# A change to a kernel

A Trainium2 kernel in raw Bass. Each change is traced through the code before it is run; then its result is given, and at the end why.

## The inputs

From the reference program:

~~~python
kernel_name = 'mk_seq_postln_d2_jaxref_r4_0bd434'
~~~

The reference program's inputs, by name, type and shape:

~~~text
L0_attn_x: float32 [2, 2048, 256]
L0_attn_W_in: float32 [1024, 256]
L0_attn_W_conv: float32 [512, 1, 4]
L0_attn_W_xproj: float32 [48, 512]
L0_attn_W_dt: float32 [512, 16]
L0_attn_b_dt: float32 [512]
L0_attn_A_log: float32 [512, 16]
L0_attn_D: float32 [512]
L0_attn_W_out: float32 [256, 512]
L0_ffn_W_in: float32 [2040, 256]
L0_ffn_b_in: float32 [2040]
L0_ffn_W_out: float32 [256, 2040]
L1_attn_Wq: float32 [256, 1024]
L1_attn_Wk: float32 [256, 256]
L1_attn_Wv: float32 [256, 256]
L1_attn_Wo: float32 [1024, 256]
L1_ffn_gate_w: float32 [64, 256]
L1_ffn_w_gate: float32 [64, 192, 256]
L1_ffn_w_up: float32 [64, 192, 256]
L1_ffn_w_down: float32 [64, 256, 192]
~~~

## The kernel

This version passes the check below. Parts that the changes do not touch are left out, as marked.

~~~python
from contextlib import ExitStack
import itertools
import math
import concourse.bass as bass
from concourse import mybir
from concourse.alu_op_type import AluOpType as ALU
ACT = mybir.ActivationFunctionType
F32 = mybir.dt.float32
F32R = mybir.dt.float32r
BF16 = mybir.dt.bfloat16
P = 128
BATCH, LENGTH, DM = 2, 2048, 256
TOKENS = BATCH * LENGTH
# ... lines 14 to 16 left out
    def __init__(self, sem, per=1, ahead=0):
        self.sem, self.per, self.ahead = sem, per, ahead
    def credit(self, eng):
        eng.sem_inc(self.sem, self.ahead * self.per)
    def at(self, rnd, k=None):
        return (rnd + self.ahead) * self.per + (self.per if k is None else k)
class Front:
    def __init__(self, nc, room, shapes, signals, ahead=0):
        self.buf, self.sig, at = {}, {}, 0
# ... lines 26 to 32 left out
        for name, per in signals.items():
            self.sig[name] = Tally(nc.alloc_semaphore(name), per, ahead)
    def sems(self):
        return [t.sem for t in self.sig.values()]
def mamba(nc, x_T, W_inT, conv_w, W_xprojT, W_dtT, b_dt, A_log, D_skip, sel_bc, ident, y_scr, tree_front, W_outT):
# ... lines 38 to 40 left out
    CHUNKS = TOKENS // TC
# ... lines 42 to 70 left out
    with ExitStack() as ctx:
        def sb(name, shape, dt=F32):
            return ctx.enter_context(nc.sbuf_tensor(name, shape, dt))
        def pb(name, shape):
            return ctx.enter_context(nc.psum_tensor(name, shape, F32))
        def tally(name, per=1, ahead=0):
            sems.append(nc.alloc_semaphore(name))
            return Tally(sems[-1], per, ahead)
# ... lines 79 to 87 left out
        idn = sb("idn1", [P, P])
# ... lines 89 to 96 left out
        sp = sb("sp", [P, DH, TC])
# ... lines 98 to 129 left out
        high_done = tally("high_done")
# ... lines 131 to 162 left out
        block = ctx.enter_context(nc.Block())
        @block.sync
        def _(sp_eng):
            def load(sem, *pairs):
                for dst, src in pairs:
                    with nc.allow_non_contiguous_dma(reason="small vectors, once"):
                        sp_eng.dma_start(dst, src).then_inc(sem, 16)
# ... lines 170 to 199 left out
        def _(pe):
# ... lines 201 to 229 left out
            def spread_c(q):
                c, _, n = parts_of(q)
# ... lines 232 to 240 left out
            def skip_input(q):
                c, hv, _ = parts_of(q)
# ... lines 243 to 303 left out
        def _(act):
# ... lines 305 to 315 left out
            def evac_dt(k, d):
                act.wait_ge(front_ps.sem, use_of("dt", k, d) + 1)
                nc.scalar.activation(delta[:, k % 2, d, :], bank("dt", k, d), ACT.Identity,
                                     bias=dt_bias[:, d:d + 1]).then_inc(front_ev.sem, 1)
# ... lines 320 to 358 left out
            def decay(s):
# ... lines 360 to 367 left out
                nc.scalar.activation(ps_a[:, s % RING, :], delta[:, c % 2, d, :], ACT.Exp,
                                     scale=neg_a[:, d, n:n + 1]).then_inc(dA_ready.sem, 1)
# ... lines 370 to 374 left out
            def carry(q):
                _, hv, n = parts_of(q)
# ... lines 377 to 454 left out
        def _(pool):
# ... lines 456 to 513 left out
        def _(dve):
# ... lines 515 to 599 left out
EPS = 1e-5
NT = TOKENS // P
# ... lines 602 to 607 left out
    sp.dma_start(front.buf["idn"], ident).then_inc(done.sem, 16)
def tree_ffn(nc, y_scr, x_rows, F_in, F_bias, F_out, up_paths, up_rights, x2_rows, x2_T, front, qkv_front, Wqk, Wv):
# ... lines 610 to 615 left out
    y_view = y_scr.rearrange("(d p) t -> p d t", p=P)
# ... lines 617 to 631 left out
    yt, w_out, idn = (front.buf[name] for name in ("yt", "w_out", "idn"))
    front_ld = front.sig["tree_front"]
    with ExitStack() as ctx:
        def sb(name, shape, dt=F32):
            return ctx.enter_context(nc.sbuf_tensor(name, shape, dt))
        def pb(name, shape):
            return ctx.enter_context(nc.psum_tensor(name, shape, F32))
        def tally(name, per=1, ahead=0):
            sems.append(nc.alloc_semaphore(name))
            return Tally(sems[-1], per, ahead)
# ... lines 642 to 663 left out
        nhalf = sb("nhalf2", [P, 1])
        eps_sb = sb("eps2", [P, 1])
# ... lines 666 to 672 left out
        in_ld = [tally("in_ld0", 32), tally("in_ld1", 32)]
# ... lines 674 to 677 left out
        nh_set = tally("nh_set")
# ... lines 679 to 706 left out
        block = ctx.enter_context(nc.Block())
        @block.sync
        def _(sp):
# ... lines 710 to 756 left out
        def _(pe):
# ... lines 758 to 840 left out
        def _(act):
# ... lines 842 to 851 left out
            def gate(g, a):
                n = STEPS * g + a
                for part in range(2):
# ... lines 855 to 857 left out
                    nc.scalar.activation(acts[:, n % 2, part, :], ps_l[:, part, :], ACT.Silu,
                                         bias=f_bias[:, a, part:part + 1]).then_inc(silu_done.sem, 1)
# ... lines 860 to 876 left out
        def _(pool):
            def inv_std(g, j, aggr, add, pw, mv, rstd, slots):
                n = tile_no(g, j) % slots
                pool.wait_ge(aggr.sem, aggr.at(g, j + 1))
                nc.gpsimd.tensor_tensor(rstd[:, n, :], mv[:, n, 1:2], eps_sb[:, :], ALU.add).then_inc(add.sem, 1)
                pool.wait_ge(add.sem, add.at(g, j + 1))
                nc.gpsimd.tensor_tensor(rstd[:, n, :], rstd[:, n, :], nhalf[:, :], ALU.pow).then_inc(pw.sem, 1)
            def first(g, j):
                inv_std(g, j, aggr1, add1, pow1, mv1, rstd1, TILES)
            def second(g, j):
                inv_std(g, j, aggr2, add2, pow2, mv2, rstd2, 2)
            nc.gpsimd.memset(nhalf[:, :], -0.5).then_inc(nh_set.sem, 1)
            nc.gpsimd.memset(eps_sb[:, :], EPS).then_inc(nh_set.sem, 1)
            pool.wait_ge(nh_set.sem, 2)
            for j in range(TILES):
                first(0, j)
            for p in range(-1, GROUPS):
                for j in range(TILES):
                    g, last = before_tile(p, j)
                    if g >= 0:
                        second(g, last)
                    if phase_x1(p) is not None:
                        first(p + 2, j)
            second(GROUPS - 1, TILES - 1)
        @block.vector
        def _(dve):
            def moments(g, j, stats, mv, r, n, stat, aggr):
                nc.vector.bn_stats(stats[:, n, :], r).then_inc(stat.sem, 1)
                dve.wait_ge(stat.sem, stat.at(g, j + 1))
                nc.vector.bn_aggr(mv[:, n, :], stats[:, n, :]).then_inc(aggr.sem, 1)
# ... lines 907 to 982 left out
HEADS, KV, HD = 16, 4, 64
# ... lines 984 to 994 left out
def qkv(nc, x2_T, rope_t, q_scr, k_scr, v_scr, front, attn_front):
    TC = 512
    CHUNKS = TOKENS // TC
    PAIRS = KV + 1
# ... lines 999 to 1004 left out
    with ExitStack() as ctx:
        def sb(name, shape, dt=F32):
            return ctx.enter_context(nc.sbuf_tensor(name, shape, dt))
        def pb(name, shape):
            return ctx.enter_context(nc.psum_tensor(name, shape, F32))
        def tally(name, per=1, ahead=0):
            sems.append(nc.alloc_semaphore(name))
            return Tally(sems[-1], per, ahead)
# ... lines 1013 to 1030 left out
        block = ctx.enter_context(nc.Block())
        @block.sync
        def _(sp):
# ... lines 1034 to 1039 left out
            with sp.Fori(0, CHUNKS // 2) as i:
                ahead = [sp.snap(((2 * i + s + 2) % CHUNKS) * TC) for s in range(2)]
# ... lines 1042 to 1064 left out
        def _(pe):
            pe.wait_ge(weights.sem, weights.at(0))
            with pe.Fori(0, CHUNKS // 2) as i:
                for s in range(2):
                    c = 2 * i + s
                    pe.wait_ge(xt_ld[s].sem, 16 * (i + 1))
                    for p in range(PAIRS):
                        slot = (s * PAIRS + p) % 2
                        if p == KV:
                            pe.wait_ge(scaled.sem, 1)
                        pe.wait_ge(odd_done.sem, odd_done.at(c, p - 1))
                        for eo in range(2):
                            for k in range(KD):
                                last = nc.tensor.matmul(ps_qk[:, slot, eo, :], w_qk[:, k, 2 * p + eo, :], xt[:, s, k, :],
                                                        start=k == 0, stop=k == KD - 1)
                        last.then_inc(qk_ps.sem, 1)
                    pe.wait_ge(v_ev.sem, v_ev.at(c - 1))
                    for n in range(PER):
                        for k in range(KD):
                            last = nc.tensor.matmul(ps_v[:, n, :], xt[:, s, k, n * P:(n + 1) * P], w_v[:, k, :],
                                                    start=k == 0, stop=k == KD - 1)
                    last.then_inc(v_ps.sem, 1)
        @block.scalar
        def _(act):
            v_ev.credit(act)
            act.wait_ge(weights.sem, weights.at(0))
            nc.scalar.activation(w_qk[:, :, 2 * KV:, :], w_qk[:, :, 2 * KV:, :], ACT.Copy, scale=float(HD ** -0.5)).then_inc(scaled.sem, 1)
            with act.Fori(0, CHUNKS // 2) as i:
                for s in range(2):
                    c = 2 * i + s
                    act.wait_ge(v_ps.sem, v_ps.at(c))
                    act.wait_ge(v_out[s].sem, v_out[s].at(i - 1))
                    nc.scalar.activation(v_sb[:, s, :, :], ps_v[:, :, :], ACT.Copy).then_inc(v_ev.sem, 1)
        @block.vector
        def _(dve):
            odd_done.credit(dve)
            dve.wait_ge(rope_first[0].sem, 16)
            with dve.Fori(0, CHUNKS // 2) as i:
                pos = [dve.snap(((2 * i + s) % (CHUNKS // 2)) * TC) for s in range(2)]
                dve.wait_ge(rope_later.sem, rope_later.at(i % 2 - 1))
                for s in range(2):
                    c = 2 * i + s
                    dve.wait_ge(rope_first[s].sem, 16)
                    for p in range(PAIRS):
                        slot = (s * PAIRS + p) % 2
                        dve.wait_ge(qk_ps.sem, qk_ps.at(c, p + 1))
                        for eo, dst, done in ((0, even, even_done), (1, odd, odd_done)):
                            nc.vector.tensor_tensor(dst[:, slot, :, :],
                                                    ps_qk[:, slot, eo:eo + 1, :].to_broadcast((P, 2, TC)),
                                                    rope[:, 1 - eo:3 - eo, bass.ds(pos[s], TC)],
                                                    ALU.mult).then_inc(done.sem, 1)
                        dve.wait_ge(even_done.sem, even_done.at(c, p + 1))
                        dve.wait_ge(odd_done.sem, odd_done.at(c, p + 1))
                        dve.wait_ge(qk_out[p].sem, qk_out[p].at(c - 1))
                        nc.vector.tensor_tensor(rot[:, p, :, :], even[:, slot, :, :], odd[:, slot, :, :],
                                                ALU.add).then_inc(rot_done.sem, 1)
    nc.clear_and_free_semaphores(sems)
    nc.all_engine_barrier()
QUEUE = (3, 0, 2, 1)
# ... lines 1124 to 1127 left out
def load_keys(sp, front, k_scr, first):
    for half in range(2):
        for eo in range(2):
            rows = slice(half * HD + eo * (HD // 2), half * HD + (eo + 1) * (HD // 2))
# ... lines 1132 to 1136 left out
def load_queries(sp, front, q_scr, first, j):
    for half in range(2):
        for eo in range(2):
            rows = slice(half * HD + eo * (HD // 2), half * HD + (eo + 1) * (HD // 2))
# ... lines 1141 to 1148 left out
def attention(nc, q_scr, k_scr, v_scr, ident, causal, attn, xs, front, route_front, Wo):
    BAND = 4
    QT = LENGTH // P
    BANDS = QT // BAND
# ... lines 1153 to 1156 left out
    CHUNKS = [[(s, j, c) for s in unit for j in range(BAND) for c in range(s + 1)] for unit in UNITS]
# ... lines 1158 to 1165 left out
    SLOTS = 4
# ... lines 1167 to 1172 left out
    NHEADS = BATCH * HEADS
    HALF = HD // 2
# ... lines 1175 to 1194 left out
    with ExitStack() as ctx:
        def sb(name, shape, dt=F32):
            return ctx.enter_context(nc.sbuf_tensor(name, shape, dt))
        def pb(name, shape):
            return ctx.enter_context(nc.psum_tensor(name, shape, F32))
        def tally(name, per=1, ahead=0):
            sems.append(nc.alloc_semaphore(name))
            return Tally(sems[-1], per, ahead)
        idn = sb("idn3", [P, P])
# ... lines 1204 to 1249 left out
        o_out = [tally("o_out%d" % s, 16, 1) for s in range(BANDS)]
# ... lines 1251 to 1256 left out
        block = ctx.enter_context(nc.Block())
        @block.sync
        def _(sp):
# ... lines 1260 to 1265 left out
            with sp.Fori(0, NGROUPS) as g:
# ... lines 1267 to 1282 left out
                with sp.Fori(0, GROUP) as j4:
                    hx = sp.snap(g * GROUP + j4)
                    nxt = sp.snap((hx + 1) % NHEADS)
# ... lines 1286 to 1307 left out
        def _(pe):
# ... lines 1309 to 1360 left out
            with pe.Fori(0, NHEADS) as hx:
                group = pe.snap(hx // GROUP)
                slot = pe.snap(group % 2)
# ... lines 1364 to 1388 left out
        def _(pool):
# ... lines 1390 to 1392 left out
            def keys(g):
                after(k_ld.sem, k_ld.at(g))
                slot = bass.ds(g % 2, 1)
# ... lines 1396 to 1407 left out
            def queries(hx, n):
                j, low = QUEUE[n], slice(HD, P)
# ... lines 1410 to 1443 left out
        def _(act):
# ... lines 1445 to 1457 left out
            def high(hx, k, g):
# ... lines 1459 to 1491 left out
        def _(dve):
# ... lines 1493 to 1509 left out
            def low(hx, k, g):
# ... lines 1511 to 1539 left out
            with dve.Fori(0, NHEADS) as hx:
                for k in range(NU):
                    def ahead(v):
# ... lines 1543 to 1565 left out
EXPERTS, TOPK, FF = 64, 8, 192
VMAX = TOKENS * TOPK
# ... lines 1568 to 1584 left out
    sp.dma_start(front.buf["idn"], ident).then_inc(done.sem, 16)
# ... lines 1586 to 1597 left out
def route(nc, attn, x2_rows, gate_wT, before, iota_e, v_first, base, e_base, iota_g, incl, limit, shift, full, lin, spare, lane,
# ... lines 1599 to 1602 left out
    SLOTS = 4
    sems = front.sems()
    w_o, idn, front_ld = front.buf["w_o"], front.buf["idn"], front.sig["front_ld3c"]
    with ExitStack() as ctx:
        def sb(name, shape, dt=F32):
            return ctx.enter_context(nc.sbuf_tensor(name, shape, dt))
        def pb(name, shape):
            return ctx.enter_context(nc.psum_tensor(name, shape, F32))
        def tally(name, per=1, ahead=0):
            sems.append(nc.alloc_semaphore(name))
            return Tally(sems[-1], per, ahead)
# ... lines 1614 to 1617 left out
        at = sb("at", [P, SLOTS, AD])
# ... lines 1619 to 1625 left out
        stats = sb("stats4", [P, 2, 6])
        mv = sb("mv4", [P, 2, 2])
        rstd = sb("rstd4", [P, 2, 1])
        log = sb("log4", [P, 2, 1])
        guess = sb("guess4", [P, 2, 1])
        square = sb("square4", [P, 2, 1])
        part = sb("part4", [P, 2, 1])
        eps_sb = sb("eps4", [P, 1])
# ... lines 1634 to 1686 left out
        nh_set = tally("nh_set4")
        in_ld = [tally("in4_ld%d" % q, 32) for q in range(SLOTS)]
# ... lines 1689 to 1692 left out
        stat = tally("stat4")
        stat_seen = tally("stat_seen4")
        aggr = tally("aggr4")
        log_done = tally("log4_done")
        guessed = tally("guessed4")
        newton = tally("newton4", 3)
# ... lines 1699 to 1722 left out
        block = ctx.enter_context(nc.Block())
        @block.sync
        def _(sp):
            def load(t):
                rows, slot = slice(t * P, (t + 1) * P), t % SLOTS
                sp.dma_start(at[:, slot, :], attn[rows, :]).then_inc(in_ld[slot].sem, 16)
                sp.dma_start(x2t[:, slot, :], x2_rows[rows, :]).then_inc(in_ld[slot].sem, 16)
# ... lines 1730 to 1763 left out
        def _(pe):
# ... lines 1765 to 1847 left out
        def _(act):
# ... lines 1849 to 1854 left out
            def inv_std(t):
                h = t % 2
                act.wait_ge(aggr.sem, aggr.at(t))
                nc.scalar.activation(log[:, h, :], mv[:, h, 1:2], ACT.Ln, bias=eps_sb[:, :]).then_inc(log_done.sem, 1)
                act.wait_ge(log_done.sem, log_done.at(t))
                if t >= 2:
                    act.wait_ge(newton.sem, newton.at(t - 2))
                nc.scalar.activation(guess[:, h, :], log[:, h, :], ACT.Exp, scale=-0.5).then_inc(guessed.sem, 1)
# ... lines 1863 to 1900 left out
        def _(pool):
            nc.gpsimd.memset(eps_sb[:, :], EPS).then_inc(nh_set.sem, 1)
            nc.gpsimd.memset(ones[:, :], 1.0).then_inc(nh_set.sem, 1)
            nc.gpsimd.memset(xe[:, :, :, DM + 2:ROW], 0.0).then_inc(pad_set.sem, 1)
            pool.wait_ge(pad_set.sem, 1)
            pool.wait_ge(consts.sem, 16 * NCONST)
            for t in range(NT):
                pool.wait_ge(copied.sem, copied.at(t))
                pool.wait_ge(dest_ready.sem, dest_ready.at(t))
                pool.sem_inc(seen.sem)
                s = t % SLOTS
                for k in range(TOPK):
                    pool.indirect_dma_start(out=xs, out_offset=bass.IndirectOffsetOnAxis(ap=dest[:, s, k:k + 1], axis=0),
                                            in_=xe[:, s, k, :], in_offset=None).then_inc(sent[s].sem, 16)
            for s in range(SLOTS):
                pool.wait_ge(sent[s].sem, sent[s].at(NT // SLOTS - 1))
        @block.vector
        def _(dve):
            def moments(t):
                h = t % 2
                dve.wait_ge(op_ps.sem, op_ps.at(t))
                nc.vector.tensor_tensor(r3[:, h, :], ps_o[:, h, 0:DM], x2t[:, t % SLOTS, :], ALU.add).then_inc(sum3.sem, 1)
                dve.wait_ge(sum3.sem, sum3.at(t))
                nc.vector.bn_stats(stats[:, h, :], r3[:, h, :]).then_inc(stat.sem, 1)
                dve.wait_ge(stat.sem, stat.at(t))
                dve.sem_inc(stat_seen.sem)
                nc.vector.bn_aggr(mv[:, h, :], stats[:, h, :]).then_inc(aggr.sem, 1)
            def norm(t):
                h = t % 2
                dve.wait_ge(guessed.sem, guessed.at(t))
                nc.vector.tensor_scalar(square[:, h, :], mv[:, h, 1:2], EPS, guess[:, h, :], ALU.add, ALU.mult).then_inc(newton.sem, 1)
                dve.wait_ge(newton.sem, newton.at(t, 1))
                nc.vector.scalar_tensor_tensor(part[:, h, :], square[:, h, :], -0.5, guess[:, h, :], ALU.mult, ALU.mult
                                               ).then_inc(newton.sem, 1)
                dve.wait_ge(newton.sem, newton.at(t, 2))
                nc.vector.scalar_tensor_tensor(rstd[:, h, :], part[:, h, :], 1.5, guess[:, h, :], ALU.add, ALU.mult
                                               ).then_inc(newton.sem, 1)
                dve.wait_ge(newton.sem, newton.at(t))
# ... lines 1939 to 1941 left out
                nc.vector.tensor_scalar(x3[:, h, :], r3[:, h, :], mv[:, h, 0:1], rstd[:, h, :], ALU.subtract,
                                        ALU.mult).then_inc(x3_ready.sem, 1)
# ... lines 1944 to 1949 left out
            def choose(t):
# ... lines 1951 to 1954 left out
                nc.vector.tensor_scalar(sc[:, :], ex[:, :], erec[:, :], None, ALU.mult).then_inc(step.sem, 1)
                after(t, 2)
                dve.sem_inc(stat_seen.sem)
                nc.vector.max(top[:, :], sc[:, :]).then_inc(step.sem, 1)
                after(t, 3)
                dve.sem_inc(stat_seen.sem)
# ... lines 1961 to 1966 left out
                nc.vector.tensor_scalar(tsum[:, :], tsum[:, :], 1e-20, None, ALU.add).then_inc(step.sem, 1)
# ... lines 1968 to 1974 left out
                nc.vector.tensor_scalar(xe[:, s, :, DM + 1], top[:, :], tsum[:, :], None, ALU.mult).then_inc(step.sem, 1)
            def overflow():
# ... lines 1977 to 1980 left out
                nc.vector.tensor_scalar(flag_b[:, :], ones[0:EXPERTS, :], flag[:, :], None, ALU.mult).then_inc(spill_step.sem, 1)
                dve.wait_ge(spill_ps.sem, 2)
                nc.vector.tensor_scalar(slot_b[:, :], ones[0:EXPERTS, :], ps_p[0:EXPERTS, EXPERTS:EXPERTS + 1], None,
                                        ALU.mult).then_inc(spill_step.sem, 1)
                nc.vector.scalar_tensor_tensor(moved[:, :], ps_p[:, 2 * EXPERTS:3 * EXPERTS], float(EXTRA), shift_sb[:, :],
                                               ALU.mult, ALU.add).then_inc(spill_step.sem, 1)
            def spilled(t):
# ... lines 1988 to 1990 left out
                nc.vector.tensor_tensor(over[:, :], over[:, :], moved[:, :], ALU.mult).then_inc(spill_step.sem, 1)
                dve.wait_ge(spill_step.sem, 6 + 3 * (t - T0))
                nc.vector.tensor_tensor(pos[:, :], ps_p[:, 0:EXPERTS], over[:, :], ALU.add).then_inc(spill_step.sem, 1)
                dve.wait_ge(spill_step.sem, 7 + 3 * (t - T0))
            def send(t):
# ... lines 1996 to 2010 left out
                nc.vector.tensor_tensor(macc[:, :], macc[:, :], chosen[:, t % 2, :], ALU.add).then_inc(counted.sem, 1)
# ... lines 2012 to 2028 left out
            nc.vector.tensor_scalar(c_f[:, :], ps_g[0:EXPERTS, 0, 0:1], e_base_sb[:, :], float(P - 1), ALU.subtract,
                                    ALU.subtract).then_inc(plan_step.sem, 1)
            nc.vector.tensor_scalar(n_i[:, :], ps_g[0:EXPERTS, 0, 0:1], e_base_sb[:, :], None, ALU.subtract).then_inc(plan_step.sem, 1)
# ... lines 2032 to 2037 left out
            nc.vector.tensor_scalar(n_b[:, :], ones[0:EXPERTS, :], n_f[:, :], float(P), ALU.mult, ALU.mult)
# ... lines 2039 to 2042 left out
            nc.vector.tensor_tensor(starts[:, :], ends[:, :], n_f[:, :], ALU.subtract).then_inc(plan_step.sem, 1)
            nc.vector.tensor_scalar(past[:, :], g_sb[:, :], ends[:, :], None, ALU.is_ge).then_inc(plan_step.sem, 1)
            plan_after(8)
            nc.vector.scalar_tensor_tensor(own[:, :], g_sb[:, :], starts[:, :], past[:, :], ALU.is_ge,
                                           ALU.subtract).then_inc(plan_step.sem, 2)
            dve.wait_ge(plan_ps.sem, 4)
            nc.vector.tensor_scalar(plan_sb[:, 2 * MAXG + EXPERTS:], ps_o[0:1, 1, MAXG - 1:MAXG], 1.0 / P, None, ALU.mult)
            nc.vector.tensor_tensor(begin[:, :], lin_sb[:, :], ps_o[:, 1, 0:MAXG], ALU.subtract).then_inc(plan_step.sem, 1)
# ... lines 2051 to 2054 left out
            nc.vector.tensor_scalar(region[:, :], whose[:, :], float(CAP), None, ALU.mult).then_inc(plan_step.sem, 1)
            dve.wait_ge(plan_ps.sem, 5)
            nc.vector.tensor_scalar(room[:, :], ps_g[:, 1, 0:MAXG], float(P), 0.0, ALU.subtract, ALU.max).then_inc(plan_step.sem, 1)
            nc.vector.tensor_scalar(away[:, :], ps_g[:, 0, 0:MAXG], float(EXTRA), float(EXPERTS * CAP - CAP), ALU.mult,
                                    ALU.add).then_inc(plan_step.sem, 1)
            plan_after(16)
            nc.vector.tensor_tensor(room[:, :], begin[:, :], room[:, :], ALU.min).then_inc(plan_step.sem, 1)
            nc.vector.tensor_tensor(first[:, :], beyond[:, :], begin[:, :], ALU.mult).then_inc(plan_step.sem, 1)
            nc.vector.tensor_tensor(away[:, :], away[:, :], region[:, :], ALU.subtract).then_inc(plan_step.sem, 1)
            plan_after(19)
            nc.vector.tensor_tensor(first[:, :], first[:, :], room[:, :], ALU.max).then_inc(plan_step.sem, 1)
            nc.vector.tensor_tensor(away[:, :], away[:, :], beyond[:, :], ALU.mult).then_inc(plan_step.sem, 1)
            plan_after(21)
            nc.vector.tensor_scalar(row[:, :], first[:, :], lane_sb[:, :], None, ALU.add).then_inc(plan_step.sem, 1)
            nc.vector.tensor_tensor(away[:, :], away[:, :], region[:, :], ALU.add).then_inc(plan_step.sem, 1)
# ... lines 2070 to 2072 left out
            nc.vector.tensor_tensor(first[:, :], first[:, :], away[:, :], ALU.add).then_inc(plan_step.sem, 1)
            plan_after(26)
            nc.vector.tensor_tensor(rows_sb[:, 0, :], fits[:, :], row[:, :], ALU.mult).then_inc(plan_step.sem, 1)
            nc.vector.tensor_scalar(plan_sb[:, MAXG:2 * MAXG], first[0:1, :], float(XROWS - P), None, ALU.min).then_inc(plan_step.sem, 1)
            plan_after(27)
            nc.vector.scalar_tensor_tensor(rows_sb[:, 1, :], rows_sb[:, 0, :], 0.0, spare_sb[:, :], ALU.is_equal,
                                           ALU.mult).then_inc(plan_step.sem, 1)
            nc.vector.tensor_scalar(rounds_sb[:, :], plan_sb[:, 2 * MAXG + EXPERTS:], TURN_GROUPS - 1, None, ALU.add
# ... lines 2081 to 2086 left out
SUM_SLOTS = 4
def sum_rows_of(nc, room):
    return Front(nc, room, {"parts": (SUM_SLOTS, TOPK + 1, DM)}, {"in6_ld%d" % s: 32 for s in range(SUM_SLOTS)})
def load_sum_x(sp, front, s, x3_rows):
    sp.dma_start(front.buf["parts"][:, s, TOPK, :], x3_rows[s * P:(s + 1) * P, :]).then_inc(front.sig["in6_ld%d" % s].sem, 16)
def load_sum_y(sp, front, s, y8):
    sp.dma_start(front.buf["parts"][:, s, 0:TOPK, :], y8[s * P * TOPK:(s + 1) * P * TOPK, :].rearrange("(t k) d -> t k d", k=TOPK)
                 ).then_inc(front.sig["in6_ld%d" % s].sem, 16)
def experts(nc, xs, plan_sb, rounds_sb, idn, weights_front, rows_front, W_guT, W_downT, y8, x3_rows, rows_in):
# ... lines 2096 to 2099 left out
    w_gu, w_d = weights_front.buf["w_gu"], weights_front.buf["w_d"][0:H2]
    xr, rows_sb = rows_front.buf["xr"], rows_front.buf["rows"]
    w_ld = [weights_front.sig["w_ld%d" % q] for q in range(WSLOTS)]
    x_ld = [rows_front.sig["x5_ld%d" % s] for s in range(XSLOTS)]
    with ExitStack() as ctx:
        def sb(name, shape, dt=F32):
            return ctx.enter_context(nc.sbuf_tensor(name, shape, dt))
        def pb(name, shape):
            return ctx.enter_context(nc.psum_tensor(name, shape, F32))
        def tally(name, per=1, ahead=0):
            sems.append(nc.alloc_semaphore(name))
            return Tally(sems[-1], per, ahead)
# ... lines 2112 to 2138 left out
        def planned(row, g):
            return plan_sb[0:1, bass.ds(row * MAXG + g, 1)]
        def round_count(eng):
            return eng.value_load(rounds_sb[0:1, 0:1], min_val=1, max_val=(MAXG - SPARE) // U)
        block = ctx.enter_context(nc.Block())
        @block.sync
        def _(sp):
            def arrived(q, load):
                sp.wait_ge(w_ld[q].sem, w_ld[q].at(load))
                sp.sem_inc(w_ready.sem)
            for q in range(WSLOTS - 1):
                arrived(q, 0)
            for s in range(SUM_SLOTS):
                load_sum_x(sp, rows_in, s, x3_rows)
            with sp.Fori(1, EXPERTS // WSLOTS) as j:
                for q in range(WSLOTS):
                    e = sp.snap(WSLOTS * j + q)
                    start = sp.value_load(plan_sb[0:1, bass.ds(2 * MAXG + WSLOTS * (j - 1) + q + 1, 1)], min_val=1, max_val=MAXG)
                    sp.wait_ge(down.sem, start + down.ahead)
                    load_expert(sp, weights_front, q, e, W_guT, W_downT)
                    arrived((q - 1) % WSLOTS, j if q else j - 1)
            arrived(WSLOTS - 1, EXPERTS // WSLOTS - 1)
            sp.wait_ge(all_out.sem, 1)
            for s in range(SUM_SLOTS):
                load_sum_y(sp, rows_in, s, y8)
        @block.tensor
        def _(pe):
            def expert(g):
                return pe.value_load(planned(0, g), min_val=0, max_val=EXPERTS - 1)
            def turn_x(s, b, loads):
                pe.wait_ge(x_ld[s].sem, 16 * loads)
                for k in range(KD):
                    last = nc.tensor.transpose(ps_x[:, b, k, :], xr[:, s, k * P:(k + 1) * P], idn[:, :])
                last.then_inc(tx.sem, 1)
            def gate_up(g, b, e):
                pe.wait_ge(w_ready.sem, e + 1)
                pe.wait_ge(xT_ev.sem, xT_ev.at(g))
                for k in range(KD):
                    last = nc.tensor.matmul(ps_gu[:, b, 0:2 * FF], xT[:, b, k, :], w_gu[:, bass.ds(e % WSLOTS, 1), k, :],
                                            start=k == 0, stop=k == KD - 1)
                last.then_inc(gu.sem, 1)
            def turn_h(g, b):
                pe.wait_ge(hid_ready.sem, hid_ready.at(g))
                for m in range(2):
                    last = nc.tensor.transpose(ps_h[0:H2, b, m, :], hid[:, b, m * H2:(m + 1) * H2], idn[:, :])
                last.then_inc(th.sem, 1)
            def output(g, b, e):
                pe.wait_ge(hT_ev.sem, hT_ev.at(g))
                pe.wait_ge(y_ready.sem, y_ready.at(g - 2))
                for m in range(2):
                    last = nc.tensor.matmul(ps_y[:, b, 0:DM], hT[:, b, m, :], w_d[:, bass.ds(e % WSLOTS, 1), m, :],
# ... lines 2190 to 2192 left out
            down.credit(pe)
# ... lines 2194 to 2204 left out
            with pe.Fori(0, rounds) as i:
                known = [pe.snap(carried[s], min_val=0, max_val=EXPERTS - 1) for s in range(3)]
# ... lines 2207 to 2214 left out
        @block.scalar
        def _(act):
            def row(g):
                return act.value_load(planned(1, g), min_val=0, max_val=XROWS - P)
            def load(g, s, c):
                act.wait_ge(y_ready.sem, y_ready.at(g - R))
                act.dma_start(xr[:, s, :], xs[bass.ds(c, P), :]).then_inc(x_ld[s].sem, 16)
# ... lines 2222 to 2230 left out
            nc.scalar.activation(warm[:, :], idn[:, 0:1], ACT.Silu)
            rounds = round_count(act)
            ahead = act.alloc_register("ahead")
            act.reg_mov(ahead, row(6))
# ... lines 2235 to 2239 left out
            with act.Fori(0, rounds) as i:
                c = act.snap(ahead, min_val=0, max_val=XROWS - P)
                for s in range(U):
                    load(U * i + s + 6, (s + 6) % R, c)
# ... lines 2244 to 2247 left out
                act.reg_mov(ahead, c)
            for s in range(6):
                act.wait_ge(x_ld[s].sem, 16 * (TURNS * rounds + 1))
                act.sem_inc(x_seen.sem)
        @block.gpsimd
        def _(pool):
            def scatter(g, q):
                pool.wait_ge(placed.sem, placed.at(g))
                pool.wait_ge(y_ready.sem, y_ready.at(g))
                pool.sem_inc(y_seen.sem)
                pool.indirect_dma_start(out=y8, out_offset=bass.IndirectOffsetOnAxis(ap=place[:, q, :], axis=0),
                                        in_=y_sb[:, q, :], in_offset=None).then_inc(y_out[q].sem, 16)
            def landed(q, n):
                pool.wait_ge(y_out[q].sem, y_out[q].at(n))
                pool.sem_inc(y_freed.sem)
            y_ready.credit(pool)
            y_freed.credit(pool)
# ... lines 2265 to 2269 left out
            with pool.Fori(1, rounds) as i:
# ... lines 2271 to 2273 left out
            for s in range(R):
                pool.wait_ge(y_out[s].sem, y_out[s].at(TURNS * rounds - 1))
                pool.sem_inc(y_seen.sem)
            pool.sem_inc(all_out.sem)
        @block.vector
        def _(dve):
            def direct(g, s, loads):
                dve.wait_ge(x_ld[s].sem, 16 * loads)
                dve.wait_ge(y_freed.sem, y_freed.at(g - R))
                nc.vector.scalar_tensor_tensor(place[:, s, :], xr[:, s, DM:DM + 1], rows_sb[:, 0, bass.ds(g, 1)],
                                               rows_sb[:, 1, bass.ds(g, 1)], ALU.mult, ALU.add).then_inc(placed.sem, 1)
            def unit(g, b):
                dve.wait_ge(gate.sem, gate.at(g))
                nc.vector.tensor_tensor(hid[:, b, :], ps_gu[:, b, FF:2 * FF], sg[:, b, :], ALU.mult).then_inc(hid_ready.sem, 1)
            def scale(g, s):
                dve.wait_ge(down.sem, down.at(g))
                nc.vector.tensor_scalar(y_sb[:, s, :], ps_y[:, s % 2, 0:DM], xr[:, s, DM + 1:DM + 2], None, ALU.mult
                                        ).then_inc(y_ready.sem, 1)
            rounds = round_count(dve)
            for g in range(3):
                direct(g, g, 1)
            for g in range(2):
                unit(g, g)
            with dve.Fori(0, rounds) as i:
                for s in range(U):
                    unit(U * i + s + 2, s % 2)
                    direct(U * i + s + 3, (s + 3) % R, TURNS * i + 1 + (s + 3) // R)
# ... lines 2301 to 2308 stand in the diff
    parts, in_ld = rows_in.buf["parts"], [rows_in.sig["in6_ld%d" % s] for s in range(SUM_SLOTS)]
    with ExitStack() as ctx:
        def sb(name, shape, dt=F32):
            return ctx.enter_context(nc.sbuf_tensor(name, shape, dt))
# ... lines 2313 to 2425 stand in the diff
           Wo, gate_wT, W_guT, W_downT, sel_bc, ident, rope_t, causal, before, iota_e, v_first, base, e_base,
           iota_g, incl, limit, shift, full, lin, spare, lane, up_paths, up_rights, out):
    def scratch(name, shape, dt=F32):
        return nc.dram_tensor(name, shape, dt).ap()
    y_scr = scratch("y_scr", (512, TOKENS))
    x2_rows = scratch("x2_rows", (TOKENS, DM))
    x2_T = scratch("x2_T", (DM, TOKENS))
    q_scr = scratch("q_scr", (BATCH * 2 * HEADS, HD // 2, LENGTH))
    k_scr = scratch("k_scr", (BATCH * 2 * KV, HD // 2, LENGTH))
    v_scr = scratch("v_scr", (TOKENS, KV * HD))
    attn = scratch("attn", (TOKENS, HEADS * HD))
    x3_rows = scratch("x3_rows", (TOKENS, DM))
    xs = scratch("xs", (XROWS, ROW))
    y8 = scratch("y8", (VMAX + 8 * P, DM))
    with ExitStack() as ctx:
        room_a = ctx.enter_context(nc.sbuf_tensor("room_a", [P, ROOM], F32))
        tree_front = tree_front_of(nc, room_a)
        mamba(nc, x_T, W_inT, conv_w, W_xprojT, W_dtT, b_dt, A_log, D_skip, sel_bc, ident, y_scr, tree_front, W_outT)
        room_b = ctx.enter_context(nc.sbuf_tensor("room_b", [P, ROOM], F32))
        qkv_front = qkv_front_of(nc, room_b)
        tree_ffn(nc, y_scr, x_rows, F_in, F_bias, F_out, up_paths, up_rights, x2_rows, x2_T, tree_front, qkv_front, Wqk, Wv)
        attn_front = attention_front_of(nc, room_a)
        qkv(nc, x2_T, rope_t, q_scr, k_scr, v_scr, qkv_front, attn_front)
        route_front = route_front_of(nc, room_b)
        attention(nc, q_scr, k_scr, v_scr, ident, causal, attn, xs, attn_front, route_front, Wo)
        weights_front = expert_weights_of(nc, room_a)
        rows_front = expert_rows_of(nc, room_b[:, ROUTE_ROOM:])
        plan_sb = ctx.enter_context(nc.sbuf_tensor("plan_sb", [1, 2 * MAXG + EXPERTS + 1], I32))
        rounds_sb = ctx.enter_context(nc.sbuf_tensor("rounds_sb", [1, 1], I32))
        route(nc, attn, x2_rows, gate_wT, before, iota_e, v_first, base, e_base, iota_g, incl, limit, shift, full, lin, spare,
              lane, x3_rows, xs, plan_sb, rounds_sb, route_front, weights_front, rows_front, W_guT, W_downT)
# ... lines 2457 to 2463 stand in the diff
    i, e, k = np.arange(P), np.arange(EXPERTS), np.arange(TOPK)
    RANK, NST = 16, 16
    n = np.arange(2 * NST)
    sel = np.zeros((64 + RANK + 2 * NST, 2 * NST, P), f)
    sel[RANK + n, n, :] = 1
    sel[64 + RANK + n, n, :] = 1
    inv = f(1) / np.power(f(10000), np.arange(0, HD, 2, dtype=f) / f(HD))
    freqs = np.arange(LENGTH, dtype=f)[:, None] * inv[None, :]
    emb = np.concatenate([freqs, freqs], -1)
    cos, sin = np.cos(emb)[:, 0::2].T, np.sin(emb)[:, 0::2].T
    rope = np.tile(np.stack([-sin, cos, sin], 1).astype(f), (GROUP, 1, 1))
    up_paths, up_rights = np.zeros((P, 2, P), f), np.full((P, 2), -P, f)
    for node in range(2 * P - 1):
        part, row = divmod(node + 1, P)
        row = row if part else row - 1
        up_rights[row, part] = 0
        at = node
# ... lines 2481 to 2494 left out
    return dict(
        sel_bc=sel, ident=np.eye(P, dtype=f), rope_t=rope,
        causal=np.triu(np.full((P, P), -2.0 ** 100, f), 1), before=(i[:, None] < i[None, :]).astype(f),
        iota_e=np.tile(e.astype(f), (P, 1)), v_first=(i[:, None] * TOPK + k[None, :] - P * TOPK).astype(f), base=base,
# ... lines 2499 to 2531 left out
~~~

## The check

Each version is built for the chip and then run in the instruction-level simulator with its race detector on. The run must end, and the outputs must be finite and agree with the reference within bounds. A version can fail by a data race, a semaphore race, a deadlock, NaN or inf, wrong values, a read of memory that it has not written, or a refusal by the build. The simulator fills memory that was never written with NaN and refuses most reads of bytes that still belong to an earlier tile. The race detector takes semaphore waits and drains, with what follows from them, as order. Queue order serves between TensorE's matmuls and transposes, except in the row-tile case below; on another engine it does not order a compute instruction's write after an earlier compute instruction's read, whatever the distance. It also counts as data races, when nothing orders them, two engines on one PSUM bank and 32-partition quadrant, reads included; two matmuls from different row tiles of one tiling mode into one bank and quadrant; and two Pool instructions in which different Q7 cores both read or both write the same 16 partitions, the cores being counted from each operand's start partition. A wait on an engine's compute instruction covers its earlier compute instructions. Most reads of SBUF or PSUM bytes last written under another tensor's name are refused, padding included.

## Change 1, to the kernel above

~~~diff
--- before.py
+++ after.py
@@ -2301,8 +2301,9 @@
                     scale(U * i + s, s % R)
     nc.clear_and_free_semaphores(sems)
     nc.all_engine_barrier()
-def combine(nc, y8, x3_rows, out, rows_in):
+def combine(nc, y8, x3_rows, out, rows_in, idn):
     SLOTS = SUM_SLOTS
+    QUARTER = TOPK // 4
     HALF = TOPK // 2
     y_view = y8[0:VMAX, :].rearrange("(t k) d -> t k d", k=TOPK)
     sems = rows_in.sems()
@@ -2313,113 +2314,142 @@
         def tally(name, per=1, ahead=0):
             sems.append(nc.alloc_semaphore(name))
             return Tally(sems[-1], per, ahead)
-        low = sb("low6", [P, 2, 2, DM])
-        high = sb("high6", [P, 2, 2, DM])
-        r4 = sb("r4", [P, 2, DM])
+        low = sb("low6", [P, 2, QUARTER, DM])
+        mid = sb("mid6", [P, 2, DM])
+        r4 = sb("r4", [P, 3, DM])
         o_sb = sb("o_sb", [P, SLOTS, DM])
         stats = sb("stats6", [P, 2, 6])
         mv = sb("mv6", [P, 2, 2])
-        nhalf = sb("nhalf6", [P, 1])
+        log = sb("log6", [P, 2, 1])
+        guess = sb("guess6", [P, 2, 1])
+        square = sb("square6", [P, 2, 1])
+        part = sb("part6", [P, 2, 1])
         rstd = sb("rstd6", [P, 2, 1])
         eps_sb = sb("eps6", [P, 1])
-        nh_set = tally("nh_set6")
+        ps_r = ctx.enter_context(nc.psum_tensor("ps_r6", [P, 2, 512], F32))
+        eps_set = tally("eps_set6")
+        high_ps = tally("high6_ps")
         low_done = tally("low6_done")
-        half_done = tally("half6_done", 1, 2)
-        high_done = tally("high6_done", 1, 2)
-        quarter = tally("quarter6", 1, 2)
-        summed = tally("summed")
+        mid_done = tally("mid6_done")
+        summed = tally("summed6")
         stat = tally("stat6")
         stat_seen = tally("stat_seen6")
         aggr = tally("aggr6")
-        add = tally("add6")
-        pw = tally("pow6")
-        o_ready = tally("o_ready", 1, 2)
-        o_out = [tally("o6_out%d" % s, 16, 1) for s in range(SLOTS)]
+        log_done = tally("log6_done")
+        guessed = tally("guessed6")
+        newton = tally("newton6", 3)
+        o_ready = tally("o_ready6")
+        o_out = [tally("o6_out%d" % s, 16) for s in range(SLOTS)]
         block = ctx.enter_context(nc.Block())
         @block.sync
         def _(sp):
-            def load(slot, rows):
-                sp.dma_start(parts[:, slot, 0:TOPK, :], y_view[rows, :, :]).then_inc(in_ld[slot].sem, 16)
-                sp.dma_start(parts[:, slot, TOPK, :], x3_rows[rows, :]).then_inc(in_ld[slot].sem, 16)
-            with sp.Fori(0, NT // SLOTS) as i:
-                ahead = [sp.snap(((SLOTS * (i + 1) + s) % NT) * P) for s in range(SLOTS)]
-                for s in range(SLOTS):
-                    sp.wait_ge(quarter.sem, quarter.at(SLOTS * i + s))
-                    load(s, bass.ds(ahead[s], P))
-            for s in range(SLOTS):
-                sp.wait_ge(in_ld[s].sem, in_ld[s].at(NT // SLOTS))
+            for t in range(SLOTS, NT):
+                s, rows = t % SLOTS, slice(t * P, (t + 1) * P)
+                sp.wait_ge(low_done.sem, low_done.at(t - SLOTS))
+                sp.wait_ge(high_ps.sem, high_ps.at(t - SLOTS))
+                sp.dma_start(parts[:, s, 0:TOPK, :], y_view[rows, :, :]).then_inc(in_ld[s].sem, 16)
+                sp.dma_start(parts[:, s, TOPK, :], x3_rows[rows, :]).then_inc(in_ld[s].sem, 16)
+        @block.tensor
+        def _(pe):
+            for t in range(NT):
+                s = t % SLOTS
+                pe.wait_ge(in_ld[s].sem, in_ld[s].at(t // SLOTS))
+                if t >= 2:
+                    pe.wait_ge(summed.sem, summed.at(t - 2))
+                for k in range(HALF, TOPK + 1):
+                    last = nc.tensor.matmul(ps_r[:, t % 2, 0:DM], idn, parts[:, s, k, :], start=k == HALF, stop=k == TOPK)
+                last.then_inc(high_ps.sem, 1)
         @block.scalar
         def _(act):
-            for o in o_out:
-                o.credit(act)
-            with act.Fori(0, NT // SLOTS) as i:
-                here = [act.snap((SLOTS * i + s) * P) for s in range(SLOTS)]
-                for s in range(SLOTS):
-                    act.wait_ge(o_ready.sem, o_ready.at(SLOTS * i + s))
-                    act.dma_start(out[bass.ds(here[s], P), :], o_sb[:, s, :]).then_inc(o_out[s].sem, 16)
+            def inv_std(t):
+                h = t % 2
+                act.wait_ge(aggr.sem, aggr.at(t))
+                nc.scalar.activation(log[:, h, :], mv[:, h, 1:2], ACT.Ln, bias=eps_sb[:, :]).then_inc(log_done.sem, 1)
+                act.wait_ge(log_done.sem, log_done.at(t))
+                if t >= 2:
+                    act.wait_ge(newton.sem, newton.at(t - 2))
+                nc.scalar.activation(guess[:, h, :], log[:, h, :], ACT.Exp, scale=-0.5).then_inc(guessed.sem, 1)
+            def store(t):
+                act.wait_ge(o_ready.sem, o_ready.at(t))
+                act.dma_start(out[t * P:(t + 1) * P, :], o_sb[:, t % SLOTS, :]).then_inc(o_out[t % SLOTS].sem, 16)
+            nc.scalar.preload_act_table_set("natural_log_exp_and_others")
+            act.wait_ge(eps_set.sem, 1)
+            for t in range(NT):
+                inv_std(t)
+                if t:
+                    store(t - 1)
+            store(NT - 1)
             for s in range(SLOTS):
                 act.wait_ge(o_out[s].sem, o_out[s].at(NT // SLOTS - 1))
         @block.gpsimd
         def _(pool):
-            def add_high(t, s, loads):
-                h = s % 2
-                pool.wait_ge(in_ld[s].sem, 32 * loads)
-                pool.wait_ge(quarter.sem, quarter.at(t - 2))
-                nc.gpsimd.tensor_tensor(high[:, h, :, :], parts[:, s, HALF:HALF + 2, :], parts[:, s, HALF + 2:TOPK, :], ALU.add
-                                        ).then_inc(half_done.sem, 1)
-                pool.wait_ge(half_done.sem, half_done.at(t))
-                nc.gpsimd.tensor_tensor(high[:, h, 0, :], high[:, h, 0, :], parts[:, s, TOPK, :], ALU.add).then_inc(high_done.sem, 1)
-            def inv_std(t, h):
-                pool.wait_ge(aggr.sem, aggr.at(t))
-                nc.gpsimd.tensor_tensor(rstd[:, h, :], mv[:, h, 1:2], eps_sb[:, :], ALU.add).then_inc(add.sem, 1)
-                pool.wait_ge(add.sem, add.at(t))
-                nc.gpsimd.tensor_tensor(rstd[:, h, :], rstd[:, h, :], nhalf[:, :], ALU.pow).then_inc(pw.sem, 1)
-            nc.gpsimd.memset(nhalf[:, :], -0.5).then_inc(nh_set.sem, 1)
-            nc.gpsimd.memset(eps_sb[:, :], EPS).then_inc(nh_set.sem, 1)
-            half_done.credit(pool)
-            high_done.credit(pool)
-            for t in range(2):
-                add_high(t, t, 1)
-            pool.wait_ge(nh_set.sem, 2)
-            with pool.Fori(0, NT // SLOTS) as i:
-                for s in range(SLOTS):
-                    inv_std(SLOTS * i + s, s % 2)
-                    add_high(SLOTS * i + s + 2, (s + 2) % SLOTS, i + 1 + (s + 2) // SLOTS)
+            nc.gpsimd.memset(eps_sb[:, :], EPS).then_inc(eps_set.sem, 1)
         @block.vector
         def _(dve):
-            def add_low(t, s, loads):
-                dve.wait_ge(in_ld[s].sem, 32 * loads)
-                nc.vector.tensor_tensor(low[:, s % 2, :, :], parts[:, s, 0:2, :], parts[:, s, 2:HALF, :], ALU.add
+            def add_low(t):
+                s = t % SLOTS
+                dve.wait_ge(in_ld[s].sem, in_ld[s].at(t // SLOTS))
+                nc.vector.tensor_tensor(low[:, t % 2, :, :], parts[:, s, 0:QUARTER, :], parts[:, s, QUARTER:HALF, :], ALU.add
                                         ).then_inc(low_done.sem, 1)
-            def add_quarters(t, s):
+            def add_mid(t):
+                h = t % 2
                 dve.wait_ge(low_done.sem, low_done.at(t))
-                dve.wait_ge(high_done.sem, high_done.at(t))
-                nc.vector.tensor_tensor(low[:, s % 2, :, :], low[:, s % 2, :, :], high[:, s % 2, :, :], ALU.add
-                                        ).then_inc(quarter.sem, 1)
-            def add_last(t, s):
-                dve.wait_ge(quarter.sem, quarter.at(t))
-                dve.wait_ge(o_ready.sem, o_ready.at(t - 2))
-                nc.vector.tensor_tensor(r4[:, s % 2, :], low[:, s % 2, 0, :], low[:, s % 2, 1, :], ALU.add).then_inc(summed.sem, 1)
-            o_ready.credit(dve)
-            quarter.credit(dve)
-            add_low(0, 0, 1)
-            add_quarters(0, 0)
-            add_last(0, 0)
-            with dve.Fori(0, NT // SLOTS) as i:
-                for s in range(SLOTS):
-                    t, h, nxt = SLOTS * i + s, s % 2, (s + 1) % SLOTS
-                    dve.wait_ge(summed.sem, summed.at(t))
-                    nc.vector.bn_stats(stats[:, h, :], r4[:, h, :]).then_inc(stat.sem, 1)
-                    add_low(t + 1, nxt, i + 1 + (s + 1) // SLOTS)
-                    dve.wait_ge(stat.sem, stat.at(t))
-                    dve.sem_inc(stat_seen.sem)
-                    nc.vector.bn_aggr(mv[:, h, :], stats[:, h, :]).then_inc(aggr.sem, 1)
-                    add_quarters(t + 1, nxt)
-                    add_last(t + 1, nxt)
-                    dve.wait_ge(pw.sem, pw.at(t))
-                    dve.wait_ge(o_out[s].sem, o_out[s].at(i - 1))
-                    nc.vector.tensor_scalar(o_sb[:, s, :], r4[:, h, :], mv[:, h, 0:1], rstd[:, h, :], ALU.subtract,
-                                            ALU.mult).then_inc(o_ready.sem, 1)
+                nc.vector.tensor_tensor(mid[:, h, :], low[:, h, 0, :], low[:, h, 1, :], ALU.add).then_inc(mid_done.sem, 1)
+            def add_high(t):
+                h = t % 2
+                dve.wait_ge(mid_done.sem, mid_done.at(t))
+                dve.wait_ge(high_ps.sem, high_ps.at(t))
+                nc.vector.tensor_tensor(r4[:, t % 3, :], ps_r[:, h, 0:DM], mid[:, h, :], ALU.add).then_inc(summed.sem, 1)
+            def add_stats(t):
+                dve.wait_ge(summed.sem, summed.at(t))
+                nc.vector.bn_stats(stats[:, t % 2, :], r4[:, t % 3, :]).then_inc(stat.sem, 1)
+            def moments(t):
+                dve.wait_ge(stat.sem, stat.at(t))
+                dve.sem_inc(stat_seen.sem)
+                nc.vector.bn_aggr(mv[:, t % 2, :], stats[:, t % 2, :]).then_inc(aggr.sem, 1)
+            def norm_square(t):
+                h = t % 2
+                dve.wait_ge(guessed.sem, guessed.at(t))
+                nc.vector.tensor_scalar(square[:, h, :], mv[:, h, 1:2], EPS, guess[:, h, :], ALU.add, ALU.mult).then_inc(newton.sem, 1)
+            def norm_part(t):
+                h = t % 2
+                dve.wait_ge(newton.sem, newton.at(t, 1))
+                nc.vector.scalar_tensor_tensor(part[:, h, :], square[:, h, :], -0.5, guess[:, h, :], ALU.mult, ALU.mult
+                                               ).then_inc(newton.sem, 1)
+            def norm_rstd(t):
+                h = t % 2
+                dve.wait_ge(newton.sem, newton.at(t, 2))
+                nc.vector.scalar_tensor_tensor(rstd[:, h, :], part[:, h, :], 1.5, guess[:, h, :], ALU.add, ALU.mult
+                                               ).then_inc(newton.sem, 1)
+            def norm_rows(t):
+                h, s = t % 2, t % SLOTS
+                dve.wait_ge(newton.sem, newton.at(t))
+                if t >= SLOTS:
+                    dve.wait_ge(o_out[s].sem, o_out[s].at(t // SLOTS - 1))
+                nc.vector.tensor_scalar(o_sb[:, s, :], r4[:, t % 3, :], mv[:, h, 0:1], rstd[:, h, :], ALU.subtract,
+                                        ALU.mult).then_inc(o_ready.sem, 1)
+            add_low(0)
+            add_mid(0)
+            add_low(1)
+            add_high(0)
+            add_mid(1)
+            add_stats(0)
+            moments(0)
+            for t in range(NT):
+                if t + 2 < NT:
+                    add_low(t + 2)
+                if t + 1 < NT:
+                    add_high(t + 1)
+                norm_square(t)
+                if t + 2 < NT:
+                    add_mid(t + 2)
+                norm_part(t)
+                if t + 1 < NT:
+                    add_stats(t + 1)
+                norm_rstd(t)
+                if t + 1 < NT:
+                    moments(t + 1)
+                norm_rows(t)
     nc.clear_and_free_semaphores(sems)
     nc.all_engine_barrier()
 def layers(nc, x_T, x_rows, W_inT, conv_w, W_xprojT, W_dtT, b_dt, A_log, D_skip, W_outT, F_in, F_bias, F_out, Wqk, Wv,
@@ -2457,7 +2487,7 @@
         room_c = ctx.enter_context(nc.sbuf_tensor("room_c", [P, SUM_SLOTS * (TOPK + 1) * DM], F32))
         rows_in = sum_rows_of(nc, room_c)
         experts(nc, xs, plan_sb, rounds_sb, route_front.buf["idn"], weights_front, rows_front, W_guT, W_downT, y8, x3_rows, rows_in)
-        combine(nc, y8, x3_rows, out, rows_in)
+        combine(nc, y8, x3_rows, out, rows_in, route_front.buf["idn"])
 def constants():
     import numpy as np
     f = np.float32
~~~

### Trace

1. The diff, in order.
   - `combine` gains an `idn` argument and `QUARTER = TOPK // 4 = 2`. HALF stays 4.
   - Tensors: `high6` and `nhalf6` go. `mid6 [P,2,256]`, a three-slot `r4`, `log6`, `guess6`, `square6`, `part6` and the PSUM tensor `ps_r6 [P,2,512]` (two banks) come in.
   - Tallies: nh_set, half, high, quarter, add and pow go. `eps_set`, `high_ps`, `mid_done`, `log_done`, `guessed` and `newton` (per 3) come in. All `ahead` values become 0 and the credits go.
   - sync: unrolled loads for t = 4..31, and no wrap-around prefetch.
   - tensor: five identity matmuls per tile into `ps_r[:, t % 2]`.
   - scalar: Ln and Exp, then the stores. gpsimd: one memset.
   - vector: a software pipeline of low, mid, high, stats, aggr and Newton steps.
   - The caller passes `route_front.buf["idn"]`.

2. Arithmetic. `add_low` gives p0+p2 and p1+p3, and `add_mid` adds the two. The PE loop `range(HALF, TOPK + 1)` covers k = 4..8, with k = 8 the x3 row. `add_high` joins both halves, so nine parts are each summed once. `start=k == HALF` opens the group and only one group is open in each bank. The guess is exp(-0.5 ln(v+eps)); then square = (v+eps)·g, part = -0.5·square·g, rstd = (part+1.5)·g. That is one correct Newton step.

3. Operands. `idn` sits in room_b, while `rows_front` was built from `room_b[:, ROUTE_ROOM:]`, and `experts` transposes with the same `idn` until its end. Nothing in `combine` writes room_b. It is used without slicing, as in `sp.dma_start(front.buf["idn"], ident)`, so an access pattern is plausible; the defining lines are left out. The output is 256 fp32 = 1 KiB in a 2 KiB bank. VectorE reads one PSUM input and one SBUF input in `add_high`, within the one-PSUM-tensor limit of the Trainium skill's PSUM page. Pool touches only SBUF.

4. Space. low 4 KiB + mid 2 + r4 3 replaces low 4 + high 4 + r4 2, plus a few [P,2,1] tensors, so usage shrinks. PSUM needs two banks. Semaphores stay at 16 new ones.

5. Do the loads count correctly? `in_ld[s].at(t // 4)` is 32 for t = 0..3, 64 at t = 4 and 256 at t = 31. The first 32 come from `load_sum_x` and `load_sum_y` in `experts`. For t = 4, SP waits `low_done` ≥ 1 and `high_ps` ≥ 1, meaning VectorE has finished slices 0..3 and PE slices 4..8 of slot 0. Both readers had already waited for the full 32, so the loads do not mix. The last load, t = 31, waits for 28 on both, and its arrival is waited for by PE and VectorE.

6. Can PE and VectorE meet in a PSUM bank? PE at t = 2 waits `summed.at(0)` = 1, after `add_high(0)` read bank 0. At t = 17 it waits 16; at t = 31 it waits 30. `add_high(t)` waits `high_ps` ≥ t+1, raised by the last of the five matmuls. Bank access alternates under waits.

7. WAR on `low` within VectorE: `add_low(t+2)` overwrites the slot `add_mid(t)` read. The order must come from a wait. `add_high(t)` waited `mid_done.at(t)`, in the prologue for t = 0 and otherwise in trip t-1, ahead of `add_low(t+2)`. Ordered.

8. WAR on `mid`: `add_mid(t+2)` overwrites what `add_high(t)` read. `add_stats(t)` waited `summed.at(t)` earlier: the prologue for t = 0, trip 14 for t = 15. Ordered. The RAW side is `mid_done.at(t+1)` before `add_high(t+1)`; `add_mid(1)` is in the prologue.

9. WAR on `r4`, three slots. Does `add_high(t+1)` race `norm_rows(t-2)`? Take t = 2: `add_high(3)` writes slot 0, read by `norm_rows(0)`, the end of trip 0. Trip 1 issues `norm_square(1)` and `norm_part(1)` waits `newton` ≥ 4; that wait covers the earlier VectorE instructions, `norm_rows(0)` included. At the tail, t = 30, `add_high(31)` writes slot 1, read by `norm_rows(28)`, covered in trip 29. Closed.

10. `stats`: `add_stats(2)` in trip 1 overwrites slot 0 read by `bn_aggr(0)`. Trip 0's `add_mid(2)` waited `low_done` ≥ 3, and `add_low(2)` was issued after that aggr. `mv`: `moments(t+1)` in trip t overwrites what `norm_rows(t-1)` read; `norm_part(t)` waits `newton.at(t,1)`, covering it even at t = 30. ScalarE's Ln(t-1) read is behind `guessed.at(t-1)`.

11. Newton temporaries. `square`, `part` and `rstd` in trip t reuse slots of t-2, whose readers are covered as in step 9. The RAW waits are 3t+1, 3t+2 and 3t+3: at t = 0 they are 1, 2, 3 and at t = 31 they are 94, 95, 96. `norm_square` reads `mv` from its own engine; `guessed.at(t)` follows `aggr.at(t)` through ScalarE, so it is ordered.

12. ScalarE. `guess` is rewritten for t after `newton.at(t-2)` = 3(t-1), past `norm_rstd(t-2)`, its last reader. `log` has a possible WAR between Ln(t) and Exp(t-2): the `aggr.at(t)` wait follows `bn_aggr(t)`, issued in trip t-1 after `norm_square(t-1)` had waited `guessed.at(t-1)`. That covers Exp(t-2). `eps_sb` is written by Pool and waited for by `eps_set` ≥ 1. Ln and Exp share the named set, per the Trainium skill's ScalarE page. Whether the builder has the preload call is not printed elsewhere.

13. Output slots. `norm_rows(4)` waits `o_out[0].at(0)` = 16 and t = 31 waits 112 on slot 3. `store(t)` follows `o_ready` ≥ t+1. The final waits are 128 each, equal to eight stores of 16.

14. Deadlock. In trip t VectorE needs `guessed(t)`. ScalarE issues it before `store(t-1)`, needing `aggr(t)` from trip t-1 and `store(t-2)`, whose `o_ready` is from trip t-2. `add_high(t+1)` needs PE tile t+1, which needs `summed(t-1)`, already given. `add_low(t+2)` needs a load dependent on tile t-2. Trip 31 skips all lookahead; no cycle appears.

15. Weighing. The semaphore clear comes after every last increment has a waiter: `high_ps`, `summed`, `newton`, `o_ready` and `o_out`. The riskiest new access is the `r4` and `mv` reuse inside VectorE, closed by `dve.wait_ge(newton.sem, newton.at(t, 1))`. The remainder is builder behaviour around `idn` and the table preload. The forecast is a pass.

Verdict before the run: it passes the check (chance of passing: 88 in 100).

### Result

The version passed the check. It also gave the right result on a Trainium2 chip.

## Why change 1 passed

A near version failed with a data race:

~~~text
RaceCondition: Single-core race (core 0)
WRITE(r4) without proper synchronization with prior op READ(r4) which is DVE instruction #6742, but this WRITE is only synchronized with DVE instructions through #6740.
Prior Instruction I-23247 : DVE TensorScalarPtr wait:S[newton6]>=3 out=[dt.float32@o_sb_set:[[1024, 128], [1, 256]]] in=[dt.float32@r4_set:[[512, 128], [1, 256]], dt.float32@mv6_set:[[4, 128], [1, 1]], dt.float32@rstd6_set:[[2, 128], [1, 1]]] op0=AluOpType.subtract reverse0=False op1=AluOpType.mult reverse1=False apply_transpose=False is_tensor_scalar_addr=False is_scalar_tensor_tensor=False is_tensor_tensor_scan=False negate_second_output=False  update:S[o_ready6]++1
[cut]
~~~

From that version to this one:

~~~diff
--- before.py
+++ after.py
@@ -2317,5 +2317,5 @@
         low = sb("low6", [P, 2, QUARTER, DM])
         mid = sb("mid6", [P, 2, DM])
-        r4 = sb("r4", [P, 2, DM])
+        r4 = sb("r4", [P, 3, DM])
         o_sb = sb("o_sb", [P, SLOTS, DM])
         stats = sb("stats6", [P, 2, 6])
@@ -2400,8 +2400,8 @@
                 dve.wait_ge(mid_done.sem, mid_done.at(t))
                 dve.wait_ge(high_ps.sem, high_ps.at(t))
-                nc.vector.tensor_tensor(r4[:, h, :], ps_r[:, h, 0:DM], mid[:, h, :], ALU.add).then_inc(summed.sem, 1)
+                nc.vector.tensor_tensor(r4[:, t % 3, :], ps_r[:, h, 0:DM], mid[:, h, :], ALU.add).then_inc(summed.sem, 1)
             def add_stats(t):
                 dve.wait_ge(summed.sem, summed.at(t))
-                nc.vector.bn_stats(stats[:, t % 2, :], r4[:, t % 2, :]).then_inc(stat.sem, 1)
+                nc.vector.bn_stats(stats[:, t % 2, :], r4[:, t % 3, :]).then_inc(stat.sem, 1)
             def moments(t):
                 dve.wait_ge(stat.sem, stat.at(t))
@@ -2427,5 +2427,5 @@
                 if t >= SLOTS:
                     dve.wait_ge(o_out[s].sem, o_out[s].at(t // SLOTS - 1))
-                nc.vector.tensor_scalar(o_sb[:, s, :], r4[:, h, :], mv[:, h, 0:1], rstd[:, h, :], ALU.subtract,
+                nc.vector.tensor_scalar(o_sb[:, s, :], r4[:, t % 3, :], mv[:, h, 0:1], rstd[:, h, :], ALU.subtract,
                                         ALU.mult).then_inc(o_ready.sem, 1)
             add_low(0)
~~~

The easiest place to break is the reuse of `r4` inside VectorE. `add_high(t + 1)` runs one tile ahead, early in trip t, before `norm_square(t)`.

In the near version with two slots, `add_high(2)` in trip 1 writes slot 0, which `norm_rows(0)` read at the end of trip 0. The message's prior instruction is that read: it waits `newton6>=3`, which is `newton.at(0)`, and writes `o_sb`. The write is likely `add_high(2)`. Its waits are `mid_done` ≥ 3 and `high_ps` ≥ 3, and both `add_mid(2)` and the PE work come before or beside `norm_rows(0)`, not after it. So coverage stops at #6740, short of #6742.

With `r4[:, t % 3, :]`, `add_high(2)` writes slot 2. Slot 0 is next written by `add_high(3)` in trip 2. By then `norm_part(1)` has waited `newton` ≥ 4, raised by `norm_square(1)`, which VectorE issued after `norm_rows(0)`. The check's rule that a wait on an engine's compute instruction covers its earlier compute instructions orders the read. The same holds to `add_high(31)` against `norm_rows(28)`.

The rule that off TensorE queue order alone does not order a compute instruction's write after an earlier compute instruction's read comes from the check, and the message shows it. `mv` keeps two slots safely because `moments(t + 1)` comes after `norm_part(t)`.

The trace in hindsight. The forecast was right, and step 9 decided it: slot 0 is rewritten by `add_high(3)` only after `newton` ≥ 4. That is the place the near version's message names.

Step 15 is false in "every last increment has a waiter". `dve.sem_inc(stat_seen.sem)` runs 32 times in `combine` and no printed line there waits on `stat_seen`. The verdict does not rest on it, since the run passed.

The result settles two doubts left open on unprinted lines or builder behaviour: in step 3, `idn` passed without slicing, and in step 12, the table preload call. The semaphore, slot and byte counts in steps 4 to 13 recount correctly.

To carry over. When a same-engine pipeline on VectorE starts computing a tile ahead, find for each reused slot the last reader and, before the new write, a wait that covers it, such as one on that reader or on a compute instruction issued after it, or an explicit drain; if the lookahead write comes before any of these, the slot count decides the race.
